# A change to a kernel

A Trainium2 kernel in raw Bass. Each change is traced through the code before it is run; then its result is given, and at the end why.

## The inputs

From the reference program:

~~~python
kernel_name = 'mk_seq_postln_d1_jaxref_r8_08e32f'
~~~

The reference program's inputs, by name, type and shape:

~~~text
L0_attn_input_feature: float32 [32, 256, 128]
L0_attn_Wq: float32 [128, 128]
L0_attn_bq: float32 [128]
L0_attn_Wk: float32 [128, 128]
L0_attn_bk: float32 [128]
L0_attn_Wv: float32 [128, 128]
L0_attn_bv: float32 [128]
L0_attn_Wfb: float32 [256, 128]
L0_attn_bfb: float32 [128]
L0_attn_Wo: float32 [128, 128]
L0_attn_bo: float32 [128]
L0_attn_g1: float32 [128]
L0_attn_b1: float32 [128]
L0_attn_g2: float32 [128]
L0_attn_b2: float32 [128]
L0_ffn_gate_w: float32 [8, 128]
L0_ffn_w1: float32 [8, 128, 128]
L0_ffn_w2: float32 [8, 128, 128]
L0_ffn_w3: float32 [8, 128, 128]
L0_ffn_w1s: float32 [1, 128, 128]
L0_ffn_w2s: float32 [1, 128, 128]
L0_ffn_w3s: float32 [1, 128, 128]
~~~

## The kernel

This version passes the check below. Parts that the changes do not touch are left out, as marked.

~~~python
from contextlib import ExitStack
import numpy as np
import concourse.bass as bass
from concourse import mybir
ALU = mybir.AluOpType
ACT = mybir.ActivationFunctionType
AX = mybir.AxisListType
F32 = mybir.dt.float32
BF16 = mybir.dt.bfloat16
U32 = mybir.dt.uint32
I32 = mybir.dt.int32
P = 128
D = 128
HEADS = 16
HS = D // HEADS
NB, T = 32, 256
C = NB * T // P
W = 3
G = 4
NG = C // G + 1
E = 8
TOPK = 2
RING = 4
PAIRS = E * (E - 1) // 2
# ... lines 25 to 34 stand in the diff
PADS_SP, PADS_FIRST = 4, 11
WORDS = -(-BLOCKS // BATCH)
EPS_ATTN, EPS_OUT = 1e-6, 1e-5
EXP_LN = "natural_log_exp_and_others"
SILU = "silu_and_others"
K_IDENT, K_TRI, K_ONES = 0, 128, 256
# ... lines 41 to 45 left out
K_BLOCK = K_WORD + WORDS
K_PART = K_BLOCK + 1
K_LESS = K_PART + 3
K_ALL = K_LESS + 2
W_QKV, W_FB, W_O, W_GATE, W_LN, W_ALL = 0, 3 * D, 5 * D, 6 * D, 6 * D + E, 6 * D + E + 5
def constants():
# ... lines 52 to 55 left out
    runs = T // C
# ... lines 57 to 79 left out
def wait(eng, sem, count):
    if not (isinstance(count, int) and count <= 0):
        eng.wait_ge(sem, count)
def build(nc, a, test=None):
    with ExitStack() as ctx:
        def sb(name, shape, dt=F32):
            return ctx.enter_context(nc.sbuf_tensor(name, shape, dt))
        def psum(name, shape):
            return ctx.enter_context(nc.psum_tensor(name, shape, F32))
        def sem(name):
            return ctx.enter_context(nc.semaphore(name))
# ... lines 91 to 93 left out
        queue_dram = a["queue_dram"]
        out_rows = a["out"].rearrange("b t d -> (b t) d")
        packed = sb("packed", [P, K_ALL + W_ALL])
        kst = packed[:, 0:K_ALL]
        weights = packed[:, K_ALL:]
        ident = kst[:, K_IDENT:K_IDENT + P]
# ... lines 100 to 109 left out
        wo = weights[:, W_O:W_O + D]
# ... lines 111 to 113 left out
        bias_row = sb("bias_row", [3, 5 * D])
        bias_rest = sb("bias_rest", [3, 2, 5 * D])
        bias_part = sb("bias_part", [3, 3, 5 * D], BF16)
        bias_some = sb("bias_some", [3, 2, 5 * D])
# ... lines 118 to 122 left out
        xh = sb("xh", [P, 2, G, D])
# ... lines 124 to 126 left out
        sc = sb("sc", [P, G, W, HEADS])
# ... lines 128 to 136 left out
        yT = sb("yT", [P, 2, G, P])
        gz = sb("gz", [P, 2, G, D])
        r3 = sb("r3", [P, 2, G, D])
        x1g = sb("x1g", [P, RING, G, ROW])
        x1T = sb("x1T", [P, 2, G, P])
# ... lines 142 to 152 left out
        one_u = sb("one_u", [P, G, TOPK], U32)
        bit = sb("bit", [P, G, TOPK], U32)
        code = sb("code", [P, G])
        hot = sb("hot", [P, 2, G, PAIRS], BF16)
        below = sb("below", [P, G, TOPK])
# ... lines 158 to 164 stand in the diff
        ps_z = psum("ps_z", [P, G, D])
        ps_t0 = psum("ps_t0", [P, G, P])
# ... lines 167 to 178 stand in the diff
        s_obn, s_bn, s_agg, s_log, s_rs, s_nb = (sem("s_" + n) for n in ("obn", "bn", "agg", "log", "rs", "nb"))
# ... lines 180 to 186 stand in the diff
        s_z, s_gz, s_r3 = sem("s_z"), sem("s_gz"), sem("s_r3")
        s_x1, s_x1t, s_x1T = sem("s_x1"), sem("s_x1t"), sem("s_x1T")
        s_logit, s_top, s_topi, s_gdif, s_gex = (sem("s_" + n) for n in ("logit", "top", "topi", "gdif", "gex"))
        s_gsum, s_grec, s_score, s_hot = (sem("s_" + n) for n in ("gsum", "grec", "score", "hot"))
# ... lines 191 to 203 stand in the diff
        o_rs = sb("o_rs", [P, RING3])
        minus_half = sb("minus_half", [P, RING3])
        pad = sb("pad", [P, ROW])
        pad_at = sb("pad_at", [P, PAIRS], I32)
        nblk_u = sb("nblk_u", [P, 2, PAIRS], U32)
# ... lines 209 to 211 left out
        past = sb("past", [P, 2, PAIRS])
        pair_at = sb("pair_at", [P, 2])
        mine = sb("mine", [P, PAIRS])
        both = sb("both", [P, 1])
        into = sb("into", [P, 2])
# ... lines 217 to 229 stand in the diff
        s_hmm, s_silu, s_hid, s_hidt, s_hidT, s_omm, s_o = (
            sem("s_" + n) for n in ("hmm", "silu", "hid", "hidt", "hidT", "omm", "o"))
        s_ost, s_omv, s_ove, s_ors, s_on = (sem("s_" + n) for n in ("ost", "omv", "ove", "ors", "on"))
        s_back = sems("s_back", RING3)
        block = ctx.enter_context(nc.Block())
        def steps(eng, body, ring, lo, hi, last):
            for t in range(lo):
                body(t, t % ring)
            with eng.Fori(lo // ring, hi // ring) as m:
                for r in range(lo % ring, lo % ring + ring):
# ... lines 240 to 246 stand in the diff
        def fill(eng, j):
            row = eng.value_load(pad_at[0:1, j:j + 1], min_val=j * CAP, max_val=j * CAP + NB * T)
            eng.dma_start(queue_dram[bass.ds(row, BS), :], pad[:]).then_inc(s_pad[j], 16)
        def word_of(eng, k):
            return eng.value_load(plan_i[0:1, 1, bass.ds(k, 1)], min_val=0, max_val=(E * E) ** BATCH - 1)
        def experts(word, rb):
            return [(word >> (6 * (rb % BATCH) + 3 * k)) & (E - 1) for k in range(TOPK)]
        def up(e):
            return wall[:, bass.ds(e, 1), 0:2].rearrange("p o w d -> p (o w d)")
        def down(e):
            return wall[:, bass.ds(e, 1), 2].rearrange("p o d -> p (o d)")
# ... lines 258 to 263 left out
        def upto(b, count=BLOCKS):
            return min(b, count - 1) + 1 if isinstance(b, int) else b + 1
        def ring_count(b, rb, ring, each):
            return (b - rb) * (each // ring) + each if not isinstance(b, int) or b >= 0 else 0
        def runs(g, first=0):
# ... lines 269 to 275 stand in the diff
        def slot_count(g, rg, each=16):
            return (g - rg) * (each // RING) + (each if rg >= 1 else 0) if not isinstance(g, int) or g >= 1 else 0
        def in_count(g, rg):
            return (g - rg) * (16 // RING) + 16
        def apart(eng, count):
            if not isinstance(count, int):
                eng.to_reg(count)
                eng.wait_ge(s_init, 1)
        @block.sync
        def _(sp):
# ... lines 286 to 304 left out
            def body(t, r):
                g = t
                if runs(g) and not (isinstance(g, int) and g < RING):
                    wait(sp, s_xh, done(g - RING))
                    load_in(g, r)
                g, rg = t - 3, (r - 3) % RING
                if runs(g, 1):
                    wait(sp, s_r3, done(g - RING, 1))
# ... lines 313 to 323 stand in the diff
            def fetch(b, rb):
                if has(b):
                    if isinstance(b, int) and b < PAIRS:
                        sp.wait_ge(s_pad[b], 16)
                    wait(sp, s_back[rb], ring_count(b - RING3, rb, RING3, 16))
                    row = sp.value_load(plan_i[0:1, 0, bass.ds(b, 1)], min_val=0, max_val=NULL)
                    sp.dma_start(xs[:, rb], queue_dram[bass.ds(row, BS), :]).then_inc(s_xs[rb], 16)
                    if isinstance(b, int) and b + PADS_FIRST < PAIRS:
                        fill(sp, b + PADS_FIRST)
            steps(sp, fetch, RING3, 2 * RING3, BLOCKS // RING3 * RING3, BLOCKS)
            for rb in range(RING3):
                sp.wait_ge(s_back[rb], 16 * ((BLOCKS - 1 - rb) // RING3 + 1))
        @block.gpsimd
        def _(pool):
# ... lines 338 to 344 stand in the diff
                      channel_multiplier=0).then_inc(s_init, 1)
            pool.memset(unit[:], 1.0).then_inc(s_init, 1)
            pool.memset(minus_half[:], -0.5).then_inc(s_init, 1)
            pool.memset(pad[:, 0:WHERE], 0.0).then_inc(s_padding, 1)
            pool.iota(pad[:, WHERE:ROW].bitcast(I32), pattern=[[0, ROW - WHERE]], base=NOWHERE,
                      channel_multiplier=0).then_inc(s_padding, 1)
            def scatter(g, rg):
                if not runs(g, 1):
                    return
# ... lines 354 to 361 stand in the diff
                if runs(g):
                    rg = (r - 3) % RING
                    pool.wait_ge(s_prob, done(g))
                    wait(pool, s_atmm, done(g - 1))
                    for j in range(W):
                        ins = pool.tensor_tensor(
# ... lines 368 to 370 left out
                    ins.then_inc(s_pv, 1)
                g = t - 5
                if runs(g, 1):
                    rg = (r - 5) % RING
                    pool.wait_ge(s_gz, done(g, 1))
# ... lines 376 to 383 stand in the diff
                    first = rb - rb % BATCH
                    apart(pool, batches(b, rb))
                    pool.wait_ge(s_ove, batches(b, rb))
                    pool.tensor_tensor(o_rs[:, first:rb + 1], o_ve[:, first:rb + 1], minus_half[:, first:rb + 1],
                                       ALU.pow).then_inc(s_ors, 1)
                    apart(pool, batches(b, rb))
# ... lines 390 to 417 stand in the diff
            dve.tensor_copy(ones[:], kst[:, K_ONES:K_ONES + P]).then_inc(s_const, 1)
            dve.tensor_copy(base[:], kst[:, K_BASE:K_BASE + PAIRS]).then_inc(s_const, 1)
            dve.wait_ge(s_init, 9)
            dve.wait_ge(s_const, 4)
            dve.tensor_tensor(rest[:], ones[:], tri[:], ALU.subtract).then_inc(s_const, 1)
            def edge(g):
                side, at0 = (0, 2) if g == 0 else (1, 4 + G * ((NG - 1) % RING))
                dve.wait_ge(s_kvb, 16)
# ... lines 426 to 432 stand in the diff
                if isinstance(g, int) and g in (0, NG - 1):
                    edge(g)
                k0 = kv[:, G * rg:G * rg + G, 0]
                window = bass.AP(k0.tensor, k0.offset, [list(k0.ap[0]), [2 * D, G], [2 * D, W], [1, D]])
                dve.tensor_tensor(prod[:], ps_q[:].unsqueeze(2).to_broadcast([P, G, W, D]), window,
                                  ALU.mult).then_inc(s_prod, 1)
            def scores(g):
                dve.wait_ge(s_prod, done(g))
                dve.tensor_reduce(sc[:], prod[:].rearrange("p g w (h d) -> p (g w h) d", h=HEADS),
                                  AX.X, ALU.add).then_inc(s_sc, 1)
# ... lines 443 to 450 stand in the diff
                dve.tensor_reduce(smax[:], sc[:].rearrange("p g w h -> p g h w"), AX.X, ALU.max).then_inc(s_max, 1)
            def excess(g):
                dve.wait_ge(s_max, done(g))
                dve.tensor_tensor(dif[:], sc[:], smax[:].unsqueeze(2).to_broadcast([P, G, W, HEADS]),
                                  ALU.subtract).then_inc(s_dif, 1)
            def gate_best(h):
                apart(dve, done(h, 1))
                dve.wait_ge(s_logit, done(h, 1))
                for i in range(G):
                    ins = dve.max(top8[:, i], ps_logit[:, i])
                ins.then_inc(s_top, 1)
            def gate_which(h):
                apart(dve, done(h, 1))
                dve.wait_ge(s_top, done(h, 1))
                for i in range(G):
                    ins = dve.max_index(top8i[:, i], top8[:, i], ps_logit[:, i])
# ... lines 467 to 496 left out
            def gate_larger(h):
                dve.wait_ge(s_score, done(h, 1))
                dve.wait_ge(s_below, done(h, 1))
                dve.tensor_tensor(larger[:], below[:], score[:, :, 0:1].to_broadcast([P, G, TOPK]), ALU.mult).then_inc(s_larger, 1)
            def gate_meta(h, rh):
                dve.wait_ge(s_larger, done(h, 1))
                dve.tensor_tensor(x1g[:, rh, :, SCORE:SCORE + TOPK], larger[:], score[:, :, 1:2].to_broadcast([P, G, TOPK]),
                                  ALU.max).then_inc(s_meta, 1)
            def gate_hot_places(h, rh):
                dve.wait_ge(s_pos, done(h, 1))
# ... lines 507 to 515 stand in the diff
            def soft_recip(g):
                dve.wait_ge(s_den, done(g))
                dve.reciprocal(rden[:], den[:]).then_inc(s_rden, 1)
            def soft_prob(g):
                dve.wait_ge(s_rden, done(g))
                wait(dve, s_pv, done(g - 1))
                dve.tensor_tensor(prob[:], ex[:], rden[:].unsqueeze(2).to_broadcast([P, G, W, HEADS]),
                                  ALU.mult).then_inc(s_prob, 1)
            def spread(kind, src):
                for i in range(G):
# ... lines 526 to 535 stand in the diff
                    apart(dve, in_count(t, r))
                    dve.wait_ge(s_xin[r], in_count(t, r))
                    if isinstance(t, int) and t == 0:
# ... lines 539 to 550 stand in the diff
                    parts.append(1)
                    ins = spread(1, ps_y)
                if parts != [2]:
                    ins.then_inc(s_bn, 1)
                return parts
            def variances(t, r, parts):
# ... lines 557 to 563 left out
                for kind in parts:
                    for i in range(G):
                        ins = dve.bn_aggr(ln_mv[:, r2, kind, i], ln_st[:, kind, i])
                ins.then_inc(s_agg, 1)
            def body(t, r):
# ... lines 569 to 578 stand in the diff
                    dve.wait_ge(s_agg, hub(t))
                    dve.wait_ge(s_rs, hub(t))
                    wait(dve, s_xh, done(t - 2))
                    wait(dve, s_yh, done(t - 6, 1))
                    wait(dve, s_x1, done(t - 8, 1))
                    dve.scalar_tensor_tensor(ln_nb[:, r % 2], ln_mv[:, r % 2, :, :, 0], -1.0, ln_rs[:, r % 2],
                                             ALU.mult, ALU.mult).then_inc(s_nb, 1)
# ... lines 586 to 588 left out
                if gate:
                    gate_best(h)
                    gate_which(h)
                    gate_bit(h)
                    gate_below(h)
# ... lines 594 to 599 stand in the diff
                    spread(2, r3[:, (r - 5) % 2]).then_inc(s_obn, 1)
                if gate:
# ... lines 602 to 608 left out
                if gate:
                    gate_scores(h)
                    gate_larger(h)
                    gate_meta(h, rh)
                if soft:
                    soft_prob(g)
            pipeline(dve, body, NG + 8)
            dve.wait_ge(s_count, 1)
            with nc.allow_low_precision(reason="whole numbers below 2 ** 24"):
                dve.tensor_copy(pad_at[:], ps_pos[:, 0]).then_inc(s_tab, 1)
                dve.tensor_tensor(nblk_u[:, 0], ps_pos[:, 0], kst[:, K_FIRST:K_FIRST + PAIRS], ALU.subtract).then_inc(s_plan, 1)
                dve.wait_ge(s_plan, 1)
                dve.tensor_scalar(nblk_u[:, 1], nblk_u[:, 0], BS.bit_length() - 1, None, ALU.logical_shift_right).then_inc(s_plan, 1)
# ... lines 622 to 624 left out
            dve.tensor_tensor_scan(end[:], unit[:], nblk[:], 0.0, ALU.mult, ALU.add).then_inc(s_plan, 1)
# ... lines 626 to 639 left out
            dve.tensor_tensor(plan[:, 1:2], both[:], kst[:, K_PLACE:K_PLACE + 1], ALU.mult).then_inc(s_plan, 1)
            dve.tensor_scalar(plan[:, 0:1], into[:, 1:2], float(NULL), None, ALU.min).then_inc(s_plan, 1)
            dve.wait_ge(s_plan, PLAN + 1)
            with nc.allow_low_precision(reason="whole numbers below 2 ** 24"):
                dve.tensor_copy(plan_i[:, 0], ps_z[0:1, 0]).then_inc(s_planned, 1)
                dve.tensor_copy(plan_i[:, 1, 0:WORDS], ps_z[0:1, 1, 0:WORDS]).then_inc(s_planned, 1)
            def weighed(b, rb):
# ... lines 647 to 663 stand in the diff
                for k in range(rb - rb % BATCH, rb + 1):
                    ins = dve.bn_aggr(o_mv[:, k], o_st[:, k])
                ins.then_inc(s_omv, 1)
            def block_variances(b, rb):
                first = rb - rb % BATCH
                dve.wait_ge(s_omv, batches(b, rb))
                dve.tensor_scalar(o_ve[:, first:rb + 1], o_mv[:, first:rb + 1, 1], EPS_OUT, None, ALU.add).then_inc(s_ove, 1)
# ... lines 671 to 677 stand in the diff
                b, rb = t - 3, (r - 3) % RING3
                if has(b):
# ... lines 680 to 694 left out
        def _(act):
# ... lines 696 to 705 left out
            def body(t, r):
# ... lines 707 to 718 left out
                if runs(g):
                    act.wait_ge(s_nb, hub(t - 1))
                    wait(act, s_xt, done(g - 2))
                    for i in range(G):
                        ins = act.activation(xh[:, rg % 2, i], xin[:, rg, i], ACT.Identity,
                                             bias=ln_nb[:, l2, 0, i:i + 1], scale=ln_rs[:, l2, 0, i:i + 1])
                    ins.then_inc(s_xh, 1)
                g, rg = t - 7, (r - 7) % RING
                if runs(g, 1):
                    act.wait_ge(s_nb, hub(t - 1))
                    wait(act, s_queue[rg], slot_count(g - RING, rg, 16 * G))
                    for i in range(G):
                        ins = act.activation(x1g[:, rg, i, 0:D], r3[:, rg % 2, i], ACT.Identity,
                                             bias=ln_nb[:, l2, 2, i:i + 1], scale=ln_rs[:, l2, 2, i:i + 1])
# ... lines 733 to 741 left out
                if runs(g):
                    act.wait_ge(s_xt, done(g))
                    wait(act, s_y, done(g - 3, 1))
                    act.activation(xT[:, rg], ps_t0[:], ACT.Identity, bias=lnp[:, 1:2], scale=lnp[:, 0:1]).then_inc(s_xT, 1)
                g, rg = t - 5, (r - 5) % RING
                if runs(g, 1):
# ... lines 748 to 753 stand in the diff
                    act.wait_ge(s_x1t, done(g, 1))
                    wait(act, s_logit, done(g - 2, 1))
                    act.activation(x1T[:, rg % 2], ps_t0[:], ACT.Identity).then_inc(s_x1T, 1)
                if not isinstance(t, int) or RING <= t < HUB:
# ... lines 758 to 764 left out
                if runs(g, 1):
                    act.wait_ge(s_nb, hub(t))
                    wait(act, s_yt, done(g - 2, 1))
                    for i in range(G):
                        ins = act.activation(yh[:, rg % 2, i], ps_y[:, i], ACT.Identity,
                                             bias=ln_nb[:, r % 2, 1, i:i + 1], scale=ln_rs[:, r % 2, 1, i:i + 1])
                    ins.then_inc(s_yh, 1)
                g, rg = t - 1, (r - 1) % RING
                if runs(g):
# ... lines 774 to 776 left out
                    if isinstance(g, int) and g == 0:
                        act.activation(kv[:, at0:at0 + 2], ps_kv[:, 0:2], ACT.Identity, scale=mask_l)
                        act.activation(kv[:, at0 + 2:at0 + 4], ps_kv[:, 2:4], ACT.Identity).then_inc(s_kv, 1)
                    elif isinstance(g, int) and g == NG - 1:
                        act.activation(kv[:, at0:at0 + 2], ps_kv[:, 0:2], ACT.Identity)
                        act.activation(kv[:, at0 + 2:at0 + 4], ps_kv[:, 2:4], ACT.Identity, scale=mask_r).then_inc(s_kv, 1)
                    else:
                        ins = act.activation(kv[:, at0:at0 + G], ps_kv[:], ACT.Identity)
                        if rg == RING - 1:
                            ins = act.activation(kv[:, 0:2], ps_kv[:, 2:4], ACT.Identity)
                        ins.then_inc(s_kv, 1)
            pipeline(act, body, NG + 8)
            act.preload_act_table_set(SILU)
            act.wait_ge(s_padding, 2)
            act.wait_ge(s_tab, TABLE)
            for j in range(PADS_SP, PADS_FIRST):
                fill(act, j)
            def body(t, r):
                b, rb = t, r
                if has(b):
                    act.wait_ge(s_xst, upto(b))
                    wait(act, s_hmm, upto(b - 2))
                    act.activation(xsT[:, rb % 2], ps_x[rb % 2][:, 0], ACT.Identity).then_inc(s_xsT, 1)
                b, rb = t - 1, (r - 1) % RING3
                if has(b):
# ... lines 802 to 815 stand in the diff
            ones3 = ones[0:3, :]
            def bias(out, part, width, copies, first=True):
                row = bias3[:, part * D:part * D + width].unsqueeze(1).to_broadcast([3, copies, width])
                pe.matmul(out, ones3, row, start=first, stop=False, skip_group_check=True)
            def turn(out, rows, first, last):
                return pe.matmul(out, rows, ident, start=first, stop=last, is_transpose=True, skip_group_check=True)
            def add(out, lhsT, rhs, stop):
                return pe.matmul(out, lhsT, rhs, start=False, stop=stop, skip_group_check=True)
            def keep_warm(products, bank=ps_s_bank):
                for _ in range(products):
                    pe.matmul(bank[:], ones[:], ones[:].unsqueeze(1).to_broadcast([P, G, P]), start=True, stop=True)
            pe.wait_ge(s_w, 16)
            pe.wait_ge(s_const, 5)
            pe.wait_ge(s_init, 9)
            keep_warm(9)
            def body(t, r):
# ... lines 832 to 838 stand in the diff
                        turn(ps_y[:, i], xT[:, rp, i + 2] if i < 2 else xT[:, rg, i - 2], i == 0, False)
                    bias(ps_y[:], 3, D, G, False)
                    for i in range(G):
                        add(ps_y[:, i], at[:, rp % 2, i + 2] if i < 2 else at[:, rg % 2, i - 2], wfb[:, 0], False)
                        mm = add(ps_y[:, i], at[:, rg % 2, i], wfb[:, 1], True)
                    mm.then_inc(s_y, 1)
                g, rg = t - 5, (r - 5) % RING
# ... lines 846 to 854 stand in the diff
                    now, last = hot[:, rg % 2], hot[:, 1 - rg % 2]
                    if isinstance(g, int) and g == 1:
                        pe.matmul(ps_pos, ones[:], base[:].unsqueeze(1).to_broadcast([P, G, PAIRS]),
                                  start=True, stop=False, skip_group_check=True)
                    else:
                        pe.wait_ge(s_hpos, done(g - 1, 1))
                        add(ps_pos, rest[:], last, False)
                        for i in range(1, G):
                            add(ps_pos[:, 0:i], ones[:], last[:, i:i + 1].to_broadcast([P, i, PAIRS]), False)
# ... lines 864 to 894 stand in the diff
                    wait(pe, s_at, done(g - 1))
                    for i in range(G):
                        for j in range(W):
                            mm = turn(ps_t1[:, i], pv[:, j, i], i == 0 and j == 0, j == W - 1)
                    mm.then_inc(s_atmm, 1)
                g, rg = t - 1, (r - 1) % RING
# ... lines 901 to 906 stand in the diff
                                           start=True, stop=True, skip_group_check=True)
                    mm.then_inc(s_kvmm, 1)
                g, rg = t - 7, (r - 7) % RING
                if runs(g, 1):
                    pe.wait_ge(s_x1T, done(g, 1))
# ... lines 912 to 917 stand in the diff
                    bias(ps_q[:], 0, D, G)
                    for i in range(G):
                        mm = add(ps_q[:, i], xT[:, (rg - 1) % RING, G - 1] if i == 0 else xT[:, rg, i - 1], wqkv[:, 0:D], True)
# ... lines 921 to 927 stand in the diff
                mm = add(ps_pos[:, 0], ones[:], hot[:, (NG - 1) % 2, i], i == G - 1)
            mm.then_inc(s_count, 1)
            keep_warm(7, ps_q)
            pe.wait_ge(s_plan, PLAN)
            pe.matmul(ps_z[0:1, 0], plan[:, 0:1], ident, start=True, stop=True, skip_group_check=True)
            pe.matmul(ps_z[0:1, 1, 0:WORDS], plan[:, 1:2], kst[:, K_WORD:K_WORD + WORDS], start=True, stop=True,
                      skip_group_check=True).then_inc(s_plan, 1)
# ... lines 935 to 938 left out
            def body(t, r):
# ... lines 940 to 942 left out
                if has(b):
                    q = rb % 2
# ... lines 945 to 953 stand in the diff
                    wait(pe, s_xsT, upto(b - 2))
                    pe.transpose(ps_x[rb % 2][:, 0], xs[:, rb, 0:D], ident).then_inc(s_xst, 1)
                b, rb = t - 3, (r - 3) % RING3
                if has(b):
# ... lines 958 to 973 stand in the diff
    import concourse.bacc as _bacc
    from concourse.bass_utils import run_bass_kernel_spmd as _run
# ... lines 976 to 982 left out
    a["queue_dram"] = nc.dram_tensor("queue_dram", (NULL + BS, ROW), F32).ap()
# ... lines 984 to 987 left out
~~~

## The check

Each version is built for the chip and then run in the instruction-level simulator with its race detector on. The run must end, and the outputs must be finite and agree with the reference within bounds. A version can fail by a data race, a semaphore race, a deadlock, NaN or inf, wrong values, a read of memory that it has not written, or a refusal by the build. The simulator fills memory that was never written with NaN and refuses most reads of bytes that still belong to an earlier tile. The race detector takes semaphore waits and drains, with what follows from them, as order. Queue order serves between TensorE's matmuls and transposes, except in the row-tile case below; on another engine it does not order a compute instruction's write after an earlier compute instruction's read, whatever the distance. It also counts as data races, when nothing orders them, two engines on one PSUM bank and 32-partition quadrant, reads included; two matmuls from different row tiles of one tiling mode into one bank and quadrant; and two Pool instructions in which different Q7 cores both read or both write the same 16 partitions, the cores being counted from each operand's start partition. A wait on an engine's compute instruction covers its earlier compute instructions. Most reads of SBUF or PSUM bytes last written under another tensor's name are refused, padding included.

## Change 1, to the kernel above

~~~diff
--- before.py
+++ after.py
@@ -25,10 +25,10 @@
 PAIR_OF = [(lo, hi) for hi in range(1, E) for lo in range(hi)]
 BS = P
 CAP = 72 * P
-NULL = PAIRS * CAP
+NULL = PAIRS * CAP - BS
 BLOCKS = NB * T // BS + PAIRS
-ROW = D + 4
-SCORE, WHERE = D, D + 2
+ROW = 2 * D + 4
+SCORE, WHERE = 2 * D, 2 * D + 2
 NOWHERE = 1 << 20
 RING3 = 16
 BATCH = 4
@@ -158,7 +158,10 @@
         score = sb("score", [P, G, TOPK])
         larger = sb("larger", [P, G, TOPK])
         hpos = sb("hpos", [P, G, PAIRS])
-        slot = sb("slot", [P, 2, G], U32)
+        slot = sb("slot", [P, RING, G], U32)
+        sh_t = sb("sh_t", [P, G * P])
+        sh_u = sb("sh_u", [P, G * P])
+        sh_hT = sb("sh_hT", [P, G, P])
         ps_kv = psum("ps_kv", [P, G, 2, D])
         ps_q = psum("ps_q", [P, G, D])
         ps_y = psum("ps_y", [P, G, D])
@@ -167,12 +170,14 @@
         ps_t1 = psum("ps_t1", [P, G, P])
         ps_s_bank = psum("ps_s", [P, G, D])
         ps_s_flat = ps_s_bank[:].rearrange("p g d -> p (g d)")
+        ps_sa = ps_kv[:, 0:2].rearrange("p g k d -> p (g k d)")
+        ps_sb = ps_kv[:, 2:4].rearrange("p g k d -> p (g k d)")
         ps_logit = ps_t0[:, 0, 0:G * E].rearrange("p (g e) -> p g e", g=G)
         ps_pos = ps_s_flat[:, 0:G * PAIRS].rearrange("p (g j) -> p g j", g=G)
         s_w, s_bias, s_kvb = sem("s_w"), sem("s_bias"), sem("s_kvb")
         s_kvedge = sem("s_kvedge")
         s_const = sem("s_const")
-        s_bpart, s_init = sem("s_bpart"), sem("s_init")
+        s_init = sem("s_init")
         s_xin = sems("s_xin", RING)
         s_edge = sem("s_edge")
         s_xres = sems("s_xres", RING)
@@ -180,7 +185,6 @@
         s_xh, s_xt, s_xT = sem("s_xh"), sem("s_xt"), sem("s_xT")
         s_kvmm, s_qmm, s_kv = sem("s_kvmm"), sem("s_qmm"), sem("s_kv")
         s_prod, s_sc, s_max, s_dif, s_exp = (sem("s_" + n) for n in ("prod", "sc", "max", "dif", "exp"))
-        s_msk = sem("s_msk")
         s_den, s_rden, s_prob, s_pv = (sem("s_" + n) for n in ("den", "rden", "prob", "pv"))
         s_atmm, s_at = sem("s_atmm"), sem("s_at")
         s_y, s_yh, s_yt, s_yT = sem("s_y"), sem("s_yh"), sem("s_yt"), sem("s_yT")
@@ -191,13 +195,14 @@
         s_bit, s_code, s_below, s_larger = (sem("s_" + n) for n in ("bit", "code", "below", "larger"))
         s_pos, s_hpos, s_slot = (sem("s_" + n) for n in ("pos", "hpos", "slot"))
         s_meta = sem("s_meta")
+        s_shmm, s_sht, s_shu, s_shid, s_shout, s_mix = (sem("s_" + n) for n in ("shmm", "sht", "shu", "shid", "shout", "mix"))
         s_queue = sems("s_queue", RING)
         wall = sb("wall", [P, E + 1, 3, D])
         xs = sb("xs", [P, RING3, ROW])
         xsT = sb("xsT", [P, 2, P])
-        silu = sb("silu", [P, 2, 3, D])
-        hid = sb("hid", [P, 2, 3, D])
-        hidT = sb("hidT", [P, 2, 3, P])
+        silu = sb("silu", [P, 2, TOPK, D])
+        hid = sb("hid", [P, 2, TOPK, D])
+        hidT = sb("hidT", [P, 2, TOPK, P])
         o_st = sb("o_st", [P, RING3, 6])
         o_mv = sb("o_mv", [P, RING3, 2])
         o_ve = sb("o_ve", [P, RING3])
@@ -217,13 +222,12 @@
         plan = sb("plan", [P, 2])
         plan_i = sb("plan_i", [1, 2, P], I32)
         ps_x = (ps_t0, ps_t1)
-        ps_ha = [ps_kv[:, 2 * q:2 * q + 2].rearrange("p g k d -> p (g k) d") for q in range(2)]
-        ps_hb = (ps_q, ps_y)
-        ps_hT = ps_z
-        ps_o = ps_s_bank[:, 0]
+        ps_h = [ps_kv[:, 2 * q:2 * q + 2].rearrange("p g k d -> p (g k) d") for q in range(2)]
+        ps_hT = (ps_z, ps_s_bank)
+        ps_o = (ps_q[:, 0], ps_y[:, 0])
         s_wx = sem("s_wx")
         s_count, s_tab, s_plan, s_planned = sem("s_count"), sem("s_tab"), sem("s_plan"), sem("s_planned")
-        s_padding, s_null = sem("s_padding"), sem("s_null")
+        s_padding = sem("s_padding")
         s_pad = sems("s_pad", PAIRS)
         s_xs = sems("s_xs", RING3)
         s_xst, s_xsT = sem("s_xst"), sem("s_xsT")
@@ -240,7 +244,7 @@
                     body(m * ring + r, r % ring)
             for t in range(hi, last):
                 body(t, t % ring)
-        def pipeline(eng, body, last, lo=2 * RING + 1):
+        def pipeline(eng, body, last, lo=2 * RING + 3):
             steps(eng, body, RING, lo, NG - 1 + lo % RING, last)
         def over_blocks(eng, body, last):
             steps(eng, body, RING3, RING3, BLOCKS // RING3 * RING3, last)
@@ -269,7 +273,7 @@
             return not isinstance(g, int) or first <= g < NG
         def done(g, first=0):
             return min(g, NG - 1) + 1 - first if isinstance(g, int) else g + (1 - first)
-        TABLE, PLAN = 1, 13
+        TABLE, PLAN = 8, 13
         HUB = NG - 1 + 6 + 1
         def hub(t):
             return min(t, HUB - 1) + 1 if isinstance(t, int) else t + 1
@@ -313,11 +317,11 @@
                     sp.dma_start(xres[:, rg], x_in[:, bass.ds(g * (G * D) - G * D, G * D)]).then_inc(s_xres[rg], 16)
             pipeline(sp, body, NG + 4, 2 * RING)
             sp.wait_ge(s_padding, 2)
-            sp.dma_start(queue_dram[NULL:NULL + BS, :], pad[:]).then_inc(s_null, 16)
+            sp.dma_start(queue_dram[NULL:NULL + BS, :], pad[:]).then_inc(s_edge, 16)
             sp.wait_ge(s_tab, TABLE)
             for j in range(PADS_SP):
                 fill(sp, j)
-            sp.wait_ge(s_null, 16)
+            sp.wait_ge(s_edge, 80)
             for i in range(RING):
                 sp.wait_ge(s_queue[i], 16 * G * (C // G // RING))
             sp.wait_ge(s_planned, 2)
@@ -338,7 +342,7 @@
             pool.iota(place_i[:], pattern=[[1, C]], base=0, channel_multiplier=C).then_inc(s_init, 1)
             pool.memset(at[:, 1], 0.0).then_inc(s_init, 1)
             pool.memset(kv[:, 0:2], 0.0).then_inc(s_init, 1)
-            pool.memset(x1g[:, :, :, D:ROW], 0.0).then_inc(s_init, 1)
+            pool.memset(x1g[:, :, :, SCORE:ROW], 0.0).then_inc(s_init, 1)
             pool.memset(xT[:, RING - 1], 0.0).then_inc(s_init, 1)
             pool.memset(ln_mv[:], 1.0).then_inc(s_init, 1)
             pool.iota(one_u[:].rearrange("p g k -> p (g k)").bitcast(I32), pattern=[[0, G * TOPK]], base=1,
@@ -354,8 +358,9 @@
                 apart(pool, done(g, 1))
                 pool.wait_ge(s_slot, done(g, 1))
                 pool.wait_ge(s_meta, done(g, 1))
+                pool.wait_ge(s_mix, done(g, 1))
                 for i in range(G):
-                    pool.indirect_dma_start(queue_dram, bass.IndirectOffsetOnAxis(ap=slot[:, rg % 2, i:i + 1], axis=0),
+                    pool.indirect_dma_start(queue_dram, bass.IndirectOffsetOnAxis(ap=slot[:, rg, i:i + 1], axis=0),
                                             x1g[:, rg, i], None).then_inc(s_queue[rg], 16)
             def body(t, r):
                 g = t - 3
@@ -376,8 +381,8 @@
                     pool.wait_ge(s_xres[rg], slot_count(g, rg))
                     wait(pool, s_x1, done(g - 2, 1))
                     pool.tensor_tensor(r3[:, rg % 2], gz[:, rg % 2], xres[:, rg], ALU.add).then_inc(s_r3, 1)
-                scatter(t - 8, (r - 8) % RING)
-            pipeline(pool, body, NG + 8)
+                scatter(t - 9, (r - 9) % RING)
+            pipeline(pool, body, NG + 9)
             def body(t, r):
                 b, rb = t - 4, (r - 4) % RING3
                 if has(b) and batch_of(b, rb):
@@ -390,28 +395,28 @@
                     pool.wait_ge(s_on, batches(b, rb))
                     for k in range(first, rb + 1):
                         pool.indirect_dma_start(out_rows, bass.IndirectOffsetOnAxis(ap=xs[:, k, WHERE:WHERE + 1].bitcast(U32), axis=0),
-                                                xs[:, k, 0:D], None, bounds_check=NB * T - 1,
+                                                xs[:, k, D:2 * D], None, bounds_check=NB * T - 1,
                                                 oob_is_err=False).then_inc(s_back[k], 16)
             over_blocks(pool, body, BLOCKS + 4)
         @block.vector
         def _(dve):
             dve.wait_ge(s_bias, 16)
-            dve.tensor_copy(bias_part[:, 0], bias_row[:]).then_inc(s_bpart, 1)
-            dve.wait_ge(s_bpart, 1)
-            dve.tensor_tensor(bias_rest[:, 0], bias_row[:], bias_part[:, 0], ALU.subtract).then_inc(s_bpart, 1)
-            dve.wait_ge(s_bpart, 2)
-            dve.tensor_copy(bias_part[:, 1], bias_rest[:, 0]).then_inc(s_bpart, 1)
-            dve.wait_ge(s_bpart, 3)
-            dve.tensor_tensor(bias_rest[:, 1], bias_rest[:, 0], bias_part[:, 1], ALU.subtract).then_inc(s_bpart, 1)
-            dve.wait_ge(s_bpart, 4)
-            dve.tensor_copy(bias_part[:, 2], bias_rest[:, 1]).then_inc(s_bpart, 1)
+            dve.tensor_copy(bias_part[:, 0], bias_row[:]).then_inc(s_tab, 1)
+            dve.wait_ge(s_tab, 1)
+            dve.tensor_tensor(bias_rest[:, 0], bias_row[:], bias_part[:, 0], ALU.subtract).then_inc(s_tab, 1)
+            dve.wait_ge(s_tab, 2)
+            dve.tensor_copy(bias_part[:, 1], bias_rest[:, 0]).then_inc(s_tab, 1)
+            dve.wait_ge(s_tab, 3)
+            dve.tensor_tensor(bias_rest[:, 1], bias_rest[:, 0], bias_part[:, 1], ALU.subtract).then_inc(s_tab, 1)
+            dve.wait_ge(s_tab, 4)
+            dve.tensor_copy(bias_part[:, 2], bias_rest[:, 1]).then_inc(s_tab, 1)
             dve.wait_ge(s_w, 16)
-            dve.wait_ge(s_bpart, 5)
-            dve.tensor_scalar(bias_some[:, 0], bias_part[:, 0], kst[0:3, K_PART:K_PART + 1], None, ALU.mult).then_inc(s_bpart, 1)
-            dve.wait_ge(s_bpart, 6)
+            dve.wait_ge(s_tab, 5)
+            dve.tensor_scalar(bias_some[:, 0], bias_part[:, 0], kst[0:3, K_PART:K_PART + 1], None, ALU.mult).then_inc(s_tab, 1)
+            dve.wait_ge(s_tab, 6)
             dve.scalar_tensor_tensor(bias_some[:, 1], bias_part[:, 1], kst[0:3, K_PART + 1:K_PART + 2], bias_some[:, 0],
-                                     ALU.mult, ALU.add).then_inc(s_bpart, 1)
-            dve.wait_ge(s_bpart, 7)
+                                     ALU.mult, ALU.add).then_inc(s_tab, 1)
+            dve.wait_ge(s_tab, 7)
             dve.scalar_tensor_tensor(bias3[:], bias_part[:, 2], kst[0:3, K_PART + 2:K_PART + 3], bias_some[:, 1],
                                      ALU.mult, ALU.add).then_inc(s_const, 1)
             dve.tensor_copy(tri[:], kst[:, K_TRI:K_TRI + P]).then_inc(s_const, 1)
@@ -426,7 +431,7 @@
                 dve.scalar_tensor_tensor(kv[:, at0:at0 + 2], kv_bias[:].unsqueeze(1).to_broadcast([P, 2, 2, D]),
                                          kst[:, K_LESS + side:K_LESS + side + 1], kv[:, at0:at0 + 2],
                                          ALU.mult, ALU.add).then_inc(s_kvedge, 1)
-                dve.wait_ge(s_kvedge, side + 1)
+                dve.wait_ge(s_kvedge, 2 * side + 1)
             def products(g, rg):
                 dve.wait_ge(s_qmm, done(g))
                 dve.wait_ge(s_kv, done(g))
@@ -443,8 +448,8 @@
                 if isinstance(g, int) and g in (0, NG - 1):
                     dve.wait_ge(s_sc, done(g))
                     i, m = (2, mask_l) if g == 0 else (3, mask_r)
-                    dve.tensor_scalar(sc[:, i], sc[:, i], m, None, ALU.mult).then_inc(s_msk, 1)
-                    dve.wait_ge(s_msk, 1 if g == 0 else 2)
+                    dve.tensor_scalar(sc[:, i], sc[:, i], m, None, ALU.mult).then_inc(s_kvedge, 1)
+                    dve.wait_ge(s_kvedge, 2 if g == 0 else 4)
             def highest(g):
                 if not isinstance(g, int) or 0 < g < NG - 1:
                     dve.wait_ge(s_sc, done(g))
@@ -507,9 +512,21 @@
                 dve.tensor_tensor(hpos[:], hot[:, rh % 2], ps_pos, ALU.mult).then_inc(s_hpos, 1)
             def gate_slots(h, rh):
                 dve.wait_ge(s_hpos, done(h, 1))
-                wait(dve, s_queue[(rh - 2) % RING], slot_count(h - 2, (rh - 2) % RING, 16 * G))
+                wait(dve, s_queue[rh], slot_count(h - RING, rh, 16 * G))
                 with nc.allow_low_precision(reason="a whole number below 2 ** 24 among zeros"):
-                    dve.tensor_reduce(slot[:, rh % 2], hpos[:], AX.X, ALU.add).then_inc(s_slot, 1)
+                    dve.tensor_reduce(slot[:, rh], hpos[:], AX.X, ALU.add).then_inc(s_slot, 1)
+            def shared_hidden(h):
+                apart(dve, done(h, 1))
+                dve.wait_ge(s_sht, done(h, 1))
+                dve.scalar_tensor_tensor(sh_u[:], sh_t[:], 1.0, ps_sa, ALU.add, ALU.mult).then_inc(s_shu, 1)
+                dve.wait_ge(s_shu, done(h, 1))
+                wait(dve, s_shout, done(h - 1, 1))
+                dve.scalar_tensor_tensor(sh_hT[:].rearrange("p g d -> p (g d)"), sh_u[:], 0.5, ps_sb,
+                                         ALU.mult, ALU.mult).then_inc(s_shid, 1)
+            def shared_sum(h, rh):
+                apart(dve, done(h, 1))
+                dve.wait_ge(s_shout, done(h, 1))
+                dve.tensor_tensor(x1g[:, rh, :, D:2 * D], ps_z[:], x1g[:, rh, :, 0:D], ALU.add).then_inc(s_mix, 1)
             def soft_sum(g):
                 dve.wait_ge(s_exp, done(g))
                 dve.tensor_reduce(den[:], ex[:].rearrange("p g w h -> p g h w"), AX.X, ALU.add).then_inc(s_den, 1)
@@ -526,10 +543,7 @@
                     ins = dve.bn_stats(ln_st[:, kind, i], src[:, i])
                 return ins
             def statistics(t, r):
-                gate = runs(t - 8, 1)
                 if isinstance(t, int) and t >= HUB:
-                    gate_hot_places(t - 8, (r - 8) % RING)
-                    gate_slots(t - 8, (r - 8) % RING)
                     return []
                 parts = []
                 if runs(t):
@@ -539,12 +553,8 @@
                         dve.wait_ge(s_edge, 32)
                     parts.append(0)
                     ins = spread(0, xin[:, r])
-                if gate:
-                    gate_hot_places(t - 8, (r - 8) % RING)
                 if runs(t - 6, 1):
                     parts.append(2)
-                if gate:
-                    gate_slots(t - 8, (r - 8) % RING)
                 if runs(t - 4, 1):
                     apart(dve, done(t - 4, 1))
                     dve.wait_ge(s_y, done(t - 4, 1))
@@ -569,10 +579,16 @@
                 parts = statistics(t, r)
                 g, rg, h, rh = t - 2, (r - 2) % RING, t - 7, (r - 7) % RING
                 soft, gate, hubs = runs(g), runs(h, 1), not isinstance(t, int) or t < HUB
+                late = runs(t - 8, 1)
                 if soft:
                     products(g, rg)
+                if late:
+                    gate_hot_places(t - 8, (r - 8) % RING)
                 if hubs:
                     variances(t, r, parts)
+                if late:
+                    gate_slots(t - 8, (r - 8) % RING)
+                    shared_hidden(t - 8)
                 if soft:
                     scores(g)
                 if hubs:
@@ -594,6 +610,8 @@
                     gate_code(h)
                     gate_label(h, rh)
                     gate_hot(h, rh)
+                if late:
+                    shared_sum(t - 8, (r - 8) % RING)
                 if runs(t - 5, 1):
                     apart(dve, done(t - 5, 1))
                     dve.wait_ge(s_r3, done(t - 5, 1))
@@ -647,17 +665,17 @@
                 q = rb % 2
                 dve.wait_ge(s_silu, upto(b))
                 wait(dve, s_hidt, upto(b - 2))
-                dve.tensor_tensor(hid[:, q, 0], silu[:, q, 0], ps_ha[q][:, 1], ALU.mult)
-                dve.scalar_tensor_tensor(hid[:, q, 1], ps_ha[q][:, 3], xs[:, rb, SCORE:SCORE + 1], silu[:, q, 1], ALU.mult, ALU.mult)
-                dve.scalar_tensor_tensor(hid[:, q, 2], ps_hb[q][:, 1], xs[:, rb, SCORE + 1:SCORE + 2], silu[:, q, 2],
-                                         ALU.mult, ALU.mult).then_inc(s_hid, 1)
+                for k in range(TOPK):
+                    ins = dve.scalar_tensor_tensor(hid[:, q, k], ps_h[q][:, 2 * k + 1], xs[:, rb, SCORE + k:SCORE + k + 1],
+                                                   silu[:, q, k], ALU.mult, ALU.mult)
+                ins.then_inc(s_hid, 1)
             def total(b, rb):
                 dve.wait_ge(s_omm, upto(b))
-                dve.tensor_tensor(xs[:, rb, 0:D], xs[:, rb, 0:D], ps_o, ALU.add).then_inc(s_o, 1)
+                dve.tensor_tensor(xs[:, rb, D:2 * D], xs[:, rb, D:2 * D], ps_o[rb % 2], ALU.add).then_inc(s_o, 1)
             def moments(b, rb):
                 apart(dve, upto(b))
                 dve.wait_ge(s_o, upto(b))
-                dve.bn_stats(o_st[:, rb], xs[:, rb, 0:D]).then_inc(s_ost, 1)
+                dve.bn_stats(o_st[:, rb], xs[:, rb, D:2 * D]).then_inc(s_ost, 1)
             def moments_of_batch(b, rb):
                 apart(dve, upto(b))
                 dve.wait_ge(s_ost, upto(b))
@@ -671,7 +689,7 @@
             def normal_batch(b, rb):
                 dve.wait_ge(s_ors, batches(b, rb))
                 for k in range(rb - rb % BATCH, rb + 1):
-                    ins = dve.tensor_scalar(xs[:, k, 0:D], xs[:, k, 0:D], o_mv[:, k, 0:1], o_rs[:, k:k + 1],
+                    ins = dve.tensor_scalar(xs[:, k, D:2 * D], xs[:, k, D:2 * D], o_mv[:, k, 0:1], o_rs[:, k:k + 1],
                                             ALU.subtract, ALU.mult)
                 ins.then_inc(s_on, 1)
             def body(t, r):
@@ -748,6 +766,12 @@
                     act.wait_ge(s_z, done(g, 1))
                     wait(act, s_r3, done(g - 2, 1))
                     act.activation(gz[:, rg % 2], ps_z[:], ACT.Gelu).then_inc(s_gz, 1)
+                g = t - 8
+                if runs(g, 1):
+                    act.wait_ge(s_shmm, done(g, 1))
+                    wait(act, s_shid, done(g - 1, 1))
+                    act.activation(sh_t[:], ps_sa, ACT.Tanh, scale=0.5).then_inc(s_sht, 1)
+                if runs(t - 5, 1):
                     act.preload_act_table_set(EXP_LN)
                 g, rg = t - 7, (r - 7) % RING
                 if runs(g, 1):
@@ -802,14 +826,14 @@
                     q = rb % 2
                     act.wait_ge(s_hmm, upto(b))
                     wait(act, s_hid, upto(b - 2))
-                    act.activation(silu[:, q, 0], ps_ha[q][:, 0], ACT.Silu)
-                    act.activation(silu[:, q, 1], ps_ha[q][:, 2], ACT.Silu, scale=xs[:, rb, SCORE:SCORE + 1])
-                    act.activation(silu[:, q, 2], ps_hb[q][:, 0], ACT.Silu, scale=xs[:, rb, SCORE + 1:SCORE + 2]).then_inc(s_silu, 1)
+                    for k in range(TOPK):
+                        ins = act.activation(silu[:, q, k], ps_h[q][:, 2 * k], ACT.Silu, scale=xs[:, rb, SCORE + k:SCORE + k + 1])
+                    ins.then_inc(s_silu, 1)
                 b, rb = t - 2, (r - 2) % RING3
                 if has(b):
                     act.wait_ge(s_hidt, upto(b))
                     wait(act, s_omm, upto(b - 2))
-                    act.activation(hidT[:, rb % 2], ps_hT[:, 0:3], ACT.Identity).then_inc(s_hidT, 1)
+                    act.activation(hidT[:, rb % 2], ps_hT[rb % 2][:, 0:TOPK], ACT.Identity).then_inc(s_hidT, 1)
             over_blocks(act, body, BLOCKS + 2)
         @block.tensor
         def _(pe):
@@ -832,7 +856,6 @@
                 g, rg = t - 4, (r - 4) % RING
                 if runs(g, 1):
                     pe.wait_ge(s_at, done(g))
-                    keep_warm(2, ps_t1)
                     wait(pe, s_yh, done(g - 1, 1))
                     rp = (rg - 1) % RING
                     for i in range(G):
@@ -846,9 +869,44 @@
                 if runs(g, 1):
                     pe.wait_ge(s_yh, done(g, 1))
                     wait(pe, s_gz, done(g - 1, 1))
+                    wait(pe, s_mix, done(t - 9, 1))
                     for i in range(G):
                         mm = pe.transpose(ps_z[:, i], yh[:, rg % 2, i], ident)
                     mm.then_inc(s_yt, 1)
+                g, rg = t - 1, (r - 1) % RING
+                if runs(g):
+                    pe.wait_ge(s_xh, done(g))
+                    wait(pe, s_topi, done(t - 8, 1))
+                    for i in range(G):
+                        mm = pe.transpose(ps_t0[:, i], xh[:, rg % 2, i], ident)
+                    mm.then_inc(s_xt, 1)
+                if isinstance(t, int) and 1 <= t < 5:
+                    keep_warm(3)
+                g, rg = t - 8, (r - 8) % RING
+                if runs(g, 1):
+                    if isinstance(g, int) and g == 1:
+                        pe.wait_ge(s_wx, 16)
+                    pe.wait_ge(s_x1T, done(g, 1))
+                    wait(pe, s_kv, done(t - 2))
+                    wait(pe, s_shid, done(g - 1, 1))
+                    turned = x1T[:, rg % 2].rearrange("p g d -> p (g d)")
+                    pe.matmul(ps_sa, wall[:, E, 0], turned, start=True, stop=True)
+                    pe.matmul(ps_sb, wall[:, E, 1], turned, start=True, stop=True).then_inc(s_shmm, 1)
+                g, rg = t - 5, (r - 5) % RING
+                if runs(g, 1):
+                    pe.wait_ge(s_yT, done(g, 1))
+                    bias(ps_z[:], 4, D, G)
+                    for i in range(G):
+                        mm = add(ps_z[:, i], yT[:, rg % 2, i], wo, True)
+                    mm.then_inc(s_z, 1)
+                g, rg = t - 7, (r - 7) % RING
+                if runs(g, 1):
+                    pe.wait_ge(s_x1, done(g, 1))
+                    wait(pe, s_xT, done(t - 1))
+                    wait(pe, s_topi, done(g - 1, 1))
+                    for i in range(G):
+                        mm = pe.transpose(ps_t0[:, i], x1g[:, rg, i, 0:D], ident)
+                    mm.then_inc(s_x1t, 1)
                 g, rg = t - 8, (r - 8) % RING
                 if runs(g, 1):
                     pe.wait_ge(s_hot, done(g, 1))
@@ -864,31 +922,6 @@
                     for i in range(G - 1):
                         add(ps_pos[:, i + 1:G], ones[:], now[:, i:i + 1].to_broadcast([P, G - 1 - i, PAIRS]), False)
                     add(ps_pos, tri[:], now, True).then_inc(s_pos, 1)
-                g, rg = t - 1, (r - 1) % RING
-                if runs(g):
-                    pe.wait_ge(s_xh, done(g))
-                    wait(pe, s_topi, done(t - 8, 1))
-                    for i in range(G):
-                        mm = pe.transpose(ps_t0[:, i], xh[:, rg % 2, i], ident)
-                    mm.then_inc(s_xt, 1)
-                if isinstance(t, int) and 1 <= t < 5:
-                    keep_warm(3)
-                g, rg = t - 5, (r - 5) % RING
-                if runs(g, 1):
-                    keep_warm(2, ps_t1)
-                    pe.wait_ge(s_yT, done(g, 1))
-                    bias(ps_z[:], 4, D, G)
-                    for i in range(G):
-                        mm = add(ps_z[:, i], yT[:, rg % 2, i], wo, True)
-                    mm.then_inc(s_z, 1)
-                g, rg = t - 7, (r - 7) % RING
-                if runs(g, 1):
-                    pe.wait_ge(s_x1, done(g, 1))
-                    wait(pe, s_xT, done(t - 1))
-                    wait(pe, s_topi, done(g - 1, 1))
-                    for i in range(G):
-                        mm = pe.transpose(ps_t0[:, i], x1g[:, rg, i, 0:D], ident)
-                    mm.then_inc(s_x1t, 1)
                 g, rg = t - 3, (r - 3) % RING
                 if runs(g):
                     pe.wait_ge(s_pv, done(g))
@@ -901,6 +934,7 @@
                 if runs(g):
                     pe.wait_ge(s_xT, done(g))
                     wait(pe, s_kv, done(g - 1))
+                    wait(pe, s_shid, done(t - 8, 1))
                     for h in range(2):
                         for i in range(2 * h, 2 * h + 2):
                             mm = pe.matmul(ps_kv[:, i].rearrange("p k d -> p (k d)"), xT[:, rg, i], wqkv[:, D:3 * D],
@@ -912,6 +946,13 @@
                     for i in range(G):
                         mm = pe.matmul(ps_logit[:, i], x1T[:, rg % 2, i], gate_t, start=True, stop=True, skip_group_check=True)
                     mm.then_inc(s_logit, 1)
+                g = t - 8
+                if runs(g, 1):
+                    pe.wait_ge(s_shid, done(g, 1))
+                    pe.wait_ge(s_gz, done(t - 5, 1))
+                    for i in range(G):
+                        mm = pe.matmul(ps_z[:, i], sh_hT[:, i], wall[:, E, 2], start=True, stop=True, skip_group_check=True)
+                    mm.then_inc(s_shout, 1)
                 g, rg = t - 1, (r - 1) % RING
                 if runs(g):
                     wait(pe, s_prod, done(g - 1))
@@ -921,7 +962,7 @@
                     mm.then_inc(s_qmm, 1)
                 if isinstance(t, int) and 1 <= t < 5:
                     keep_warm(6)
-            pipeline(pe, body, NG + 8, 2 * RING + 2)
+            pipeline(pe, body, NG + 8)
             pe.wait_ge(s_hpos, NG - 1)
             add(ps_pos[:, 0], rest[:], hot[:, (NG - 1) % 2, 0], False)
             for i in range(1, G):
@@ -945,9 +986,8 @@
                     ea, eb = experts(words[rb // BATCH], rb)
                     pe.wait_ge(s_xsT, upto(b))
                     wait(pe, s_hid, upto(b - 2))
-                    pe.matmul(ps_ha[q][:, 0:2], xsT[:, q], wall[:, E, 0:2], start=True, stop=True, skip_group_check=True)
-                    pe.matmul(ps_ha[q][:, 2:4], xsT[:, q], up(ea), start=True, stop=True, skip_group_check=True)
-                    pe.matmul(ps_hb[q][:, 0:2], xsT[:, q], up(eb), start=True, stop=True).then_inc(s_hmm, 1)
+                    pe.matmul(ps_h[q][:, 0:2], xsT[:, q], up(ea), start=True, stop=True, skip_group_check=True)
+                    pe.matmul(ps_h[q][:, 2:4], xsT[:, q], up(eb), start=True, stop=True, skip_group_check=True).then_inc(s_hmm, 1)
                 b, rb = t, r
                 if has(b):
                     pe.wait_ge(s_xs[rb], ring_count(b, rb, RING3, 16))
@@ -958,16 +998,15 @@
                     q = rb % 2
                     ea, eb = experts(words[rb // BATCH], rb)
                     pe.wait_ge(s_hidT, upto(b))
-                    wait(pe, s_o, upto(b - 1))
-                    pe.matmul(ps_o, hidT[:, q, 0], wall[:, E, 2], start=True, stop=False)
-                    pe.matmul(ps_o, hidT[:, q, 1], down(ea), start=False, stop=False)
-                    pe.matmul(ps_o, hidT[:, q, 2], down(eb), start=False, stop=True).then_inc(s_omm, 1)
+                    wait(pe, s_o, upto(b - 2))
+                    pe.matmul(ps_o[q], hidT[:, q, 0], down(ea), start=True, stop=False)
+                    pe.matmul(ps_o[q], hidT[:, q, 1], down(eb), start=False, stop=True).then_inc(s_omm, 1)
                 b, rb = t - 2, (r - 2) % RING3
                 if has(b):
                     pe.wait_ge(s_hid, upto(b))
-                    wait(pe, s_hidT, upto(b - 1))
-                    for k in range(3):
-                        mm = pe.transpose(ps_hT[:, k], hid[:, rb % 2, k], ident)
+                    wait(pe, s_hidT, upto(b - 2))
+                    for k in range(TOPK):
+                        mm = pe.transpose(ps_hT[rb % 2][:, k], hid[:, rb % 2, k], ident)
                     mm.then_inc(s_hidt, 1)
             over_blocks(pe, body, BLOCKS + 3)
 def kernel(**inputs):
~~~

### Trace

1. The hunks, in order.
- Constants: `NULL` falls by `BS`, `ROW` goes 132 to 260, and `SCORE` and `WHERE` move to 256 and 258.
- SBUF: `slot` has RING buffers; `sh_t`, `sh_u` and `sh_hT` are new; `silu`, `hid` and `hidT` shrink to TOPK.
- PSUM: `ps_sa` and `ps_sb` alias the two `ps_kv` banks; `ps_h`, `ps_hT` and `ps_o` are reassigned.
- Semaphores: `s_bpart` folds into `s_tab`, `s_msk` into `s_kvedge`, `s_null` into `s_edge`; six `s_sh*`/`s_mix` are added; `TABLE` is 8.
- Loops: the default `lo` of `pipeline` goes from 9 to 11; PE loses its explicit 10; Pool's scatter moves to t-9 with `NG + 9`.
- DVE: `late` gate steps, `shared_hidden`, `shared_sum`, and the queue's second D columns.
- ACT: Tanh at t-8, with the EXP_LN preload now under t-5.
- PE: reordered blocks, shared expert products, two experts per block, double-buffered `ps_o` and `ps_hT`.

2. Rows. PAIRS = 28 and CAP = 9216, so the queue has 28*9216 = 258048 rows and NULL is 257920. Could the null block overlap pair 27? Its fill starts at most at 27*9216 + 8192 = 257024 and covers 128 rows, ending at 257152. The null block starts later, so it closes. NULL is below 2^24.

3. Merged counts. `s_tab`: the bias chain makes increments 1 to 7, each waited before the next, and `pad_at` makes the eighth, equal to `TABLE = 8`. `s_kvedge`: edge of group 0 gives 1, its mask 2, edge of group 16 gives 3, its mask 4. `2 * side + 1` is 1 and 3, and the mask waits are 2 and 4, provided group 16 still reaches both helpers with an integer g. `sp.wait_ge(s_edge, 80)` needs 64 from edge loads; those lines are left out.

4. `ps_kv` sharing. Shared products of t-8 wait `wait(pe, s_kv, done(t - 2))`, so the previous K/V were copied out. The next K/V product waits `wait(pe, s_shid, done(t - 8, 1))`; `s_shid` follows `s_shu`, which follows `s_sht`, so both readers have ended. Closed.

5. `ps_z` sharing. Shared output waits `s_gz` of t-5, the last reader of the bank. The next transposes wait `wait(pe, s_mix, done(t - 9, 1))`, the DVE read of one trip earlier. Closed.

6. New SBUF buffers. `sh_t` is rewritten after `s_shid` of g-1. `sh_u` is rewritten after `s_sht` of h, which ACT issued after `s_shid` of h-1, so the earlier DVE read has ended. `sh_hT` waits `s_shout` of h-1. `x1g[..., D:2D]` is written after `gate_slots` waited `s_queue[rh]` for h-RING, on the same queue. Could `x1T[rg % 2]` be overwritten under the shared matmul of g-2? ACT waits `s_x1t` of g, whose PE transpose at trip g+7 stands behind the shared matmul of g-2 at trip g+6; the wait covers it. The `wall` loader behind `s_wx` is left out.

7. Is there a cycle inside one trip, say t = 9? PE issues `ps_sa` and `ps_sb` after `s_x1T` of group 1, then the position products, then K/V behind `s_shid`. DVE reaches `shared_hidden` after `s_pos`, which PE issues earlier, and after ACT's Tanh. `shared_sum` needs `s_shout`; PE reaches it after the logits of t-7, which DVE's preceding gate steps also need. No cycle shows here.

8. The loop bounds. `steps(eng, body, RING, lo, NG - 1 + lo % RING, last)` with C = 8192/128 = 64 and NG = 64/4 + 1 = 17.
- Before, lo = 9: hi = 17, `Fori(2, 4)`, r from 1 to 4. Trips are 9..12 and 13..16, then Python trips from 17.
- Now lo = 11: hi = 16 + 3 = 19, `Fori(2, 4)`, r from 3 to 6. Trips are 11..14 and 15..18, then Python trips from 19.
- SP keeps lo = 8, trips 8..15, and trip 16 in Python.
Trips 17 and 18 on DVE, ACT and PE therefore have a symbolic t. Does anything still guard the group number there?

9. `runs` returns `not isinstance(g, int) or first <= g < NG`, which is true for every symbolic g. In DVE's `statistics` the early return needs an integer t, and `if runs(t):` is taken. On trip 17, r = 17 % 4 = 1, so DVE executes `dve.wait_ge(s_xin[r], in_count(t, r))`. `in_count` gives (17 - 1) * (16 // 4) + 16 = 80.

10. What can `s_xin[1]` reach? SP calls `load_in(g, r)` for g = t under `runs(g)`. Its symbolic trips end at 15 and trip 16 is slot 0; its Python trips 17 to 20 fail `g < NG`. Slot 1 gets groups 1, 5, 9 and 13. As a check of 16 per group, `in_count(13, 1)` = 48 + 16 = 64, and the passing wait for group 13 is the last on that slot. The body of `load_in` is left out, but SP has no group 17 to load, so the count of 80 is not produced on the printed calls.

11. Was this wait also reached before the change? With lo = 9 the last symbolic trip was 16, slot 0, count (16 - 0) * 4 + 16 = 80, and slot 0 does get groups 0, 4, 8, 12 and 16: five times 16. Trip 17 was a Python integer, so `runs(17)` was false. PE's former lo of 10 stopped at 17, where its smallest offset, t-1, is group 16. The former values fitted; 11 does not fit DVE.

12. Other effects of the same bound. PE on trip 18 would take g = t-1 = 17 and wait `s_xh` at 18 for a group that does not exist. ACT on trip 17 has symbolic group 16 and misses its `mask_r` branch. DVE on trip 18 would miss `edge` of group 16, undercutting the proviso of step 3. Pool's smallest offset is t-3, so trip 18 gives group 15 and Pool is safe.

13. Can the rest move on without DVE? `products(t - 2)` for group 15 stands behind the blocked wait on DVE's queue, so `s_prod`, `s_sc` and `s_prob` of that group never come. PE waits on `s_pv` and Pool on `s_prob`. SP later waits on `s_queue` totals of 256, which need scatters of groups whose gates never ran. All engines stop.

14. The block phase: `ps_h[q]` is one bank per parity, `ps_o` and `ps_hT` one bank per parity, with waits at b-2. `wait(pe, s_hid, upto(b - 2))` protects `ps_h`, and `s_o` and `s_hidT` at b-2 match. No fault stands out, and this phase lies behind the stop.

15. Weighing. The certain fault is the loop extended to trip 18: DVE waits for 80 on `s_xin[1]`, which gets four loads. The skipped masks come later or go unread. The hidden `s_wx` and `s_edge` counts remain unsettled but have no printed fault. The forecast is a hang.

Verdict before the run: it deadlocks (chance of passing: 4 in 100).

### Result

The version deadlocked.

~~~text
DeadlockException: Deadlock detected!
simulate(): machine quiescent with 43 timeline(s) still parked — deadlock:
  core 0 I-1706: parked on SemWait { wait: SyncWait { sync_type: semaphore, id: 134, ant_name: Some("s_prob"), wait_mode: sem_ge_reg, wait_value: None, wait_reg: Some("Pool_tmp_1703") }, receive_overhead_ns: 8 }
  core 0 I-182: parked on SemWait { wait: SyncWait { sync_type: semaphore, id: 177, ant_name: Some("s_tab"), wait_mode: sem_ge_imm, wait_value: Some(8), wait_reg: None }, receive_overhead_ns: 0 }
  core 0 I-2871: parked on SemWait { wait: SyncWait { sync_type: semaphore, id: 107, ant_name: Some("s_xin1"), wait_mode: sem_ge_reg, wait_value: None, wait_reg: Some("DVE_tmp_2747") }, receive_overhead_ns: 7 }
  core 0 I-4501: parked on SemWait { wait: SyncWait { sync_type: semaphore, id: 117, ant_name: Some("s_agg"), wait_mode: sem_ge_reg, wait_value: None, wait_reg: Some("Activation_tmp_4498") }, receive_overhead_ns: 8 }
  core 0 I-6145: parked on SemWait { wait: SyncWait { sync_type: semaphore, id: 168, ant_name: Some("s_shid"), wait_mode: sem_ge_reg, wait_value: None, wait_reg: Some("PE_tmp_5880") }, receive_overhead_ns: 29 }
[cut]
~~~

## Trying a fix

Steps 8 to 13 found it: `s_xin1`, parked on DVE, is trip 17's wait for 80. PE's `s_shid` is likely that trip's K/V wait for 9. A repair must give DVE and ACT `lo` 9, while PE and Pool need 10 to keep trip 9 in Python.

~~~diff
--- before.py
+++ after.py
@@ -245,5 +245,5 @@
             for t in range(hi, last):
                 body(t, t % ring)
-        def pipeline(eng, body, last, lo=2 * RING + 3):
+        def pipeline(eng, body, last, lo=2 * RING + 1):
             steps(eng, body, RING, lo, NG - 1 + lo % RING, last)
         def over_blocks(eng, body, last):
@@ -383,5 +383,5 @@
                     pool.tensor_tensor(r3[:, rg % 2], gz[:, rg % 2], xres[:, rg], ALU.add).then_inc(s_r3, 1)
                 scatter(t - 9, (r - 9) % RING)
-            pipeline(pool, body, NG + 9)
+            pipeline(pool, body, NG + 9, 2 * RING + 2)
             def body(t, r):
                 b, rb = t - 4, (r - 4) % RING3
@@ -963,5 +963,5 @@
                 if isinstance(t, int) and 1 <= t < 5:
                     keep_warm(6)
-            pipeline(pe, body, NG + 8)
+            pipeline(pe, body, NG + 8, 2 * RING + 2)
             pe.wait_ge(s_hpos, NG - 1)
             add(ps_pos[:, 0], rest[:], hot[:, (NG - 1) % 2, 0], False)
~~~

DVE and ACT run symbolic trips 9 to 16, PE and Pool 10 to 17, so no symbolic group exceeds 16 and the edge masks stay in Python. Group 1's PE branches and Pool's empty `scatter(0)` also stay there. At trip 9, DVE's slot wait is (-3 - 1) * 16 + 64 = 0. The main risk is a fault past the old stop, such as the partly hidden count of 80 on `s_edge`. Chance of passing: 82 in 100.

The patched version passed the check.

The pass confirms that lowering the starts removes the hang and that the check finds no other fault in the patched version, which was not run on a chip. It cures the fault and takes back only change 1's common start of 11 for DVE, ACT, PE and Pool; SP kept its 8 throughout. "A repair must give DVE and ACT `lo` 9" and "PE and Pool need 10" are too narrow. By `steps`, a start of 12 gives loop trips 12 to 15, which keeps the groups of all four engines in range, and Pool would also be safe at 11, as step 12 says; the passing run tests neither. Pool's hunk was not tested alone.

## Why change 1 failed

The rule comes from the code: `runs` bounds only Python integers, so `lo`, with the end that `steps` gets from it, must keep every symbolic group inside its range and away from the groups that have a branch for Python integers only. Before the change each engine's start, SP's 8, PE's 10 or the default 9, did so.

The Trainium skill's page on debugging hangs names unsatisfiable semaphore waits as a cause, so a chip would hang too (not run).

The trace in hindsight. The verdict was right; steps 8 to 10 decided it.

Step 13 is false in "PE waits on `s_pv`". On trip 17 PE's `s_pv` wait is for group 14, which Pool can raise because DVE supplied that group's `prob` on trip 16; the message has PE on `s_shid`. SP is at `s_tab`, before the `s_queue` waits that step names.

Step 5 leaves out the last trips. From trip 22 no transposes of t-5 run, so their `s_mix` wait is absent. PE's wait for `s_shid` then covers the earlier `shared_sum`, which DVE issued before it.

Step 12's further faults, the missed `mask_r` and `edge` and PE's group 17, are real and absent from the patched version, through its bounds.

Steps 3, 6 and 10 rested partly on left-out loaders. The patched version keeps the merged counts and the loaders, so its pass settles steps 3 and 6 for the simulator; the message's `s_xin1` settles step 10.

To carry over. When a change moves the start of a register-counted loop whose end is computed from that start, recompute the first and last symbolic trips for every engine. Test both against each group offset whose range guard or special branch works only on Python integers.
